# A change to a kernel

A Trainium2 kernel in raw Bass. Each change is traced through the code before it is run; then its result is given, and at the end why.

## The inputs

The reference program's inputs, by name, type and shape:

~~~text
x: float32 [4, 512, 128]
cond_1024: float32 [4, 128]
ctx_1024: float32 [4, 77, 128]
L0_xcond_attn1_wq: float32 [128, 1024]
L0_xcond_attn1_wk: float32 [128, 1024]
L0_xcond_attn1_wv: float32 [128, 1024]
L0_xcond_attn1_wo: float32 [1024, 128]
L0_xcond_attn1_bo: float32 [128]
L0_xcond_attn2_wq: float32 [128, 1024]
L0_xcond_attn2_wk: float32 [128, 1024]
L0_xcond_attn2_wv: float32 [128, 1024]
L0_xcond_attn2_wo: float32 [1024, 128]
L0_xcond_attn2_bo: float32 [128]
L0_xcond_ff_w1: float32 [128, 1024]
L0_xcond_ff_b1: float32 [1024]
L0_xcond_ff_w2: float32 [512, 128]
L0_xcond_ff_b2: float32 [128]
L0_xcond_norm1_w: float32 [128, 256]
L0_xcond_norm1_b: float32 [256]
L0_xcond_norm2_w: float32 [128, 256]
L0_xcond_norm2_b: float32 [256]
L0_xcond_norm3_w: float32 [128, 256]
L0_xcond_norm3_b: float32 [256]
L0_ffn_ln_g: float32 [128]
L0_ffn_ln_b: float32 [128]
L0_ffn_Wq: float32 [128, 1024]
L0_ffn_Wk: float32 [128, 1024]
L0_ffn_Wv: float32 [128, 1024]
L0_ffn_q_scale: float32 [16, 1, 64]
L0_ffn_k_scale: float32 [16, 1, 64]
L0_ffn_Wo: float32 [1024, 128]
L0_ffn_gate_w: float32 [128, 8]
L0_ffn_gate_b: float32 [8]
L0_ffn_w1: float32 [8, 128, 512]
L0_ffn_b1: float32 [8, 512]
L0_ffn_w2: float32 [8, 512, 128]
L0_ffn_b2: float32 [8, 128]
L1_xcond_W: float32 [128, 128]
L1_xcond_kernel: float32 [256, 384]
L1_xcond_recurrent_kernel: float32 [128, 384]
L1_xcond_bias: float32 [384]
L1_ffn_gate_w: float32 [8, 128]
L1_ffn_w1: float32 [8, 128, 512]
L1_ffn_w2: float32 [8, 512, 128]
~~~

## The kernel

This version passes the check below. Parts that the changes do not touch are left out, as marked.

~~~python
import math
from contextlib import ExitStack
import concourse.bass as bass
from concourse import mybir
F32 = mybir.dt.float32
BF16 = mybir.dt.bfloat16
U32 = mybir.dt.uint32
ALU = mybir.AluOpType
ACT = mybir.ActivationFunctionType
AX = mybir.AxisListType
P = 128
B = 4
S = 512
NT = S // P
CTX = 77
# ... lines 16 to 25 left out
GATE_C, GATE_ALL = 34, 98
# ... lines 27 to 34 left out
CHUNK = 8
# ... lines 36 to 38 left out
def layer_norm(nc, ln, name, src, eps_sb, ident, rows_out=None, cols_out=None, scale=None, shift=None,
               add_to=None, gain_rows=None, bias_rows=None, per=NT, at=0, ahead=None):
    n_tiles = B * per
    with ExitStack() as ctx:
        def sb(n, shape):
            return ctx.enter_context(nc.sbuf_tensor(f"{name}_{n}", shape, F32))
# ... lines 45 to 80 left out
        def _(act):
            wait(act, "aggr", 1)
            act.activation(std[:], mv[:, :, 1], ACT.Sqrt, bias=eps_sb).then_inc(ln["sqrt"].sem, 1)
            if cols_out is not None:
                for b in range(B):
                    wait(act, "turned", b + 1)
                    act.activation(cols_out(b), tp[b][:, 0:per * P], ACT.Identity, bias=shift(b), scale=scale(b))
# ... lines 88 to 107 left out
def attention(nc, spent, name, h_cols, y, wqkv, wo, weights, ident, out_bias=None, masks=None, norm=None, q_scale=1.0, on_pool=None, then=None):
    causal = masks is not None
    U = 2 * NT
# ... lines 111 to 118 left out
    with ExitStack() as ctx:
        def sb(n, shape, dt=F32):
            return ctx.enter_context(nc.sbuf_tensor(f"{name}_{n}", shape, dt))
# ... lines 122 to 129 left out
        negmax, total, rtotal = sb("negmax", [P, U]), sb("total", [P, U]), sb("rtotal", [P, U])
# ... lines 131 to 142 left out
        eps, cols_out, scale, shift = then
# ... lines 144 to 277 left out
        def _(act):
            act.preload_act_table_set("natural_log_exp_and_others")
            def take_qk(it):
                if norm is None:
                    wait_positive(act, s_pq, it + 1)
                    act.activation(q_sb[:], sc[0][:], ACT.Copy, scale=q_scale).then_inc(s_qe, 1)
                    wait_positive(act, s_pk, it + 1)
                    act.activation(k_sb[:], sc[1][:], ACT.Copy).then_inc(s_ke, 1)
# ... lines 286 to 289 left out
            def norms(it):
                for i in range(2):
                    wait_positive(act, s_ss, it * 2 + i + 1)
                    wait_positive(act, (s_qe, s_ke)[i], it)
                    act.activation(rnorm[:, i, :], sc[2 + i][:], ACT.Ln, bias=eps_l2[i],
                                   scale=(q_scale ** -2, 1.0)[i]).then_inc(s_ln, 1)
                    wait_positive(act, s_ln, it * 2 + i + 1)
                    act.activation(rnorm[:, i, :], rnorm[:, i, :], ACT.Exp, scale=-0.5).then_inc(s_rn, 1)
            def exponentials(it, u):
                wait_positive(act, s_max, it * U + u + 1)
                act.activation(probs[:, u % 4, 0:keys(u // 2)], sc[u % 4][:, 0:keys(u // 2)], ACT.Exp,
                               bias=negmax[:, u:u + 1], accum_out=total[:, u:u + 1]).then_inc(s_exp, 1)
            def take_turned(it, u):
                wait_positive(act, s_pt, it * U + u + 1)
                act.activation(probs_t[:, u % 4, 0:ktiles(u // 2), :],
                               pt[u % 2][:, 0:ktiles(u // 2) * P].rearrange("p (t q) -> p t q", q=P),
                               ACT.Copy).then_inc(s_pte, 1)
            def take_v(it):
                wait_positive(act, s_pv, it + 1)
                act.activation(v_sb[:], vb[:].rearrange("p (t d) -> p t d", d=P), ACT.Copy).then_inc(s_ve, 1)
# ... lines 310 to 344 left out
            for b in range(B):
                act.wait_ge(s_nturn, b + 1)
                act.activation(cols_out(b), sc[b][:], ACT.Identity, bias=shift(b), scale=scale(b))
        @block.vector
        def _(dve):
# ... lines 350 to 353 left out
            def normalise(it, u):
                wait_positive(dve, s_exp, it * U + u + 1)
                dve.reciprocal(rtotal[:, u:u + 1], total[:, u:u + 1]).then_inc(s_rt, 1)
                wait_positive(dve, s_rt, it * U + u + 1)
                row = probs[:, u % 4, 0:keys(u // 2)]
                dve.tensor_scalar(row, row, rtotal[:, u:u + 1], None, ALU.mult).then_inc(s_pn, 1)
# ... lines 360 to 429 left out
def first_causal(nc, spent, name, h_cols, y, wqkv, wo, weights, ident, masks, norm, q_scale, kc, vc):
# ... lines 431 to 435 left out
    with ExitStack() as ctx:
        def sb(n, shape, dt=F32):
            return ctx.enter_context(nc.sbuf_tensor(f"{name}_{n}", shape, dt))
# ... lines 439 to 446 left out
        negmax, total, rtotal = sb("negmax", [P, 2 * B]), sb("total", [P, 2 * B]), sb("rtotal", [P, 2 * B])
# ... lines 448 to 544 left out
        def _(act):
# ... lines 546 to 551 left out
            def norms(it):
                for i in range(2):
                    act.wait_ge(s_ss, it * 2 + i + 1)
                    wait_positive(act, (s_qe, s_ke)[i], it)
                    act.activation(rnorm[:, i, :], ss[:], ACT.Ln, bias=eps_l2[i], scale=(q_scale ** -2, 1.0)[i]).then_inc(s_ln, 1)
                    act.wait_ge(s_ln, it * 2 + i + 1)
                    act.activation(rnorm[:, i, :], rnorm[:, i, :], ACT.Exp, scale=-0.5).then_inc(s_rn, 1)
            def exponentials(it, j):
# ... lines 560 to 562 left out
                for b in range(B):
                    u = j * B + b
                    act.activation(probs[:, j, b, :], sc[j][:, place(b)], ACT.Exp, bias=negmax[:, u:u + 1],
# ... lines 566 to 575 left out
        def _(pool):
            for it in range(NP):
                for j in range(2):
                    pool.wait_ge(s_rt, it * 2 + j + 1)
                    pool.tensor_tensor(probs[:, j, :, :], probs[:, j, :, :],
                                       rtotal[:, j * B:(j + 1) * B].rearrange("p (b a) -> p b a", a=1).broadcast_to([P, B, P]), ALU.mult)\
                        .then_inc(s_pn, 1)
        @block.vector
        def _(dve):
# ... lines 585 to 588 left out
            def reciprocals(it, j):
                dve.wait_ge(s_exp, it * 2 * B + (j + 1) * B)
                wait_positive(dve, s_pn, (it - 1) * 2 + j + 1)
                dve.reciprocal(rtotal[:, j * B:(j + 1) * B], total[:, j * B:(j + 1) * B]).then_inc(s_rt, 1)
# ... lines 593 to 645 left out
def context_attention(nc, spent, name, h_cols, y, keys, outs, s_outs, ident, out_bias, then, ahead, x, x_bias):
    H = 2 * NP
    NTT = B * NT
    HALF = H // 2 * CTX
    CHUNKS = -(-H * CTX // P)
    with ExitStack() as ctx:
        def sb(n, shape):
            return ctx.enter_context(nc.sbuf_tensor(f"{name}_{n}", shape, F32))
# ... lines 654 to 656 left out
        top, total, rtotal = sb("top", [P, 2, H // 2]), sb("total", [P, 2, H // 2]), sb("rtotal", [P, 2, H // 2])
# ... lines 658 to 663 left out
        eps, cols_out, scale, shift = then
# ... lines 665 to 731 left out
        def _(act):
            act.preload_act_table_set("natural_log_exp_and_others")
            for i in range(NTT + 2):
                if i < NTT:
                    for u in (2 * i, 2 * i + 1):
                        act.wait_ge(s_shift, u + 1)
                        wait_positive(act, s_pt, 3 * (i - 3) + 3)
                        act.activation(half_of(u), shifted[:, u % 2, :], ACT.Exp).then_inc(s_exp, 1)
                if i >= 2:
                    n = i - 2
                    for k in range(3):
                        act.wait_ge(s_pt, 3 * n + k + 1)
                        lo, hi = 4 * k, min(4 * k + 4, CHUNKS)
                        act.activation(probs_t[:, n % 2, lo:hi, :], pt[k][:, 0:(hi - lo) * P].rearrange("p (t q) -> p t q", q=P),
                                       ACT.Copy).then_inc(s_pte, 1)
            for b in range(B):
                act.wait_ge(s_nturn, b + 1)
                act.activation(cols_out(b), turned(b), ACT.Identity, bias=shift(b), scale=scale(b))
        @block.gpsimd
        def _(pool):
# ... lines 752 to 760 left out
            for u in range(2 * NTT):
# ... lines 762 to 765 left out
                pool.tensor_tensor(row, row, rtotal[:, u % 2, :].rearrange("p (h a) -> p h a", a=1).broadcast_to([P, H // 2, CTX]),
# ... lines 767 to 770 left out
        def _(dve):
# ... lines 772 to 782 left out
            def reciprocals(u):
                dve.wait_ge(s_total, u + 1)
                wait_positive(dve, s_pn, u - 1)
                dve.reciprocal(rtotal[:, u % 2, :], total[:, u % 2, :]).then_inc(s_rt, 1)
# ... lines 787 to 830 left out
def feed_forward(nc, spent, h_cols, x, y, weights):
    with ExitStack() as ctx:
        def sb(n, shape):
            return ctx.enter_context(nc.sbuf_tensor(f"ff_{n}", shape, F32))
# ... lines 835 to 862 left out
        def _(act):
            act.wait_ge(s_w, 48)
            with act.Fori(0, B) as b:
                for f in range(FC):
# ... lines 867 to 869 left out
                    act.activation(gate[:, f % 2, :], gt[f % 2][:], ACT.Gelu, bias=b1_sb[:, FC + f:FC + f + 1])\
# ... lines 871 to 888 left out
def first_experts(nc, spent, name, h_cols, acc, gates, w1, w2, weights):
    w1_sb, w2_sb, b1_sb, s_w, s_b1 = weights
    RING = len(s_w)
    with ExitStack() as ctx:
# ... lines 893 to 929 left out
        def _(act):
            act.wait_ge(s_b1, 16)
            for n in range(E * FC):
# ... lines 933 to 935 left out
                act.activation(hidden[:, e % 2, f, :], up[n % 2][:], ACT.Gelu_apprx_tanh, bias=b1_sb[:, e, f:f + 1]).then_inc(s_gelu, 1)
# ... lines 937 to 946 left out
def best_experts(nc, name, h_cols, h_rows, x, gw, ident, numbers, known, scratch, w1, w2, out, s_out):
    UNITS, RING = E * B, 8
    with ExitStack() as ctx:
        def sb(n, shape, dt=F32):
            return ctx.enter_context(nc.sbuf_tensor(f"{name}_{n}", shape, dt))
# ... lines 952 to 956 left out
        top, total, rtotal = (sb(n, [P, B]) for n in ("top", "total", "rtotal"))
# ... lines 958 to 1075 left out
        def _(act):
            act.wait_ge(s_step, 2)
            act.activation(expd[:], shifted[:], ACT.Exp).then_inc(s_exp, 1)
# ... lines 1079 to 1083 left out
        def _(dve):
# ... lines 1085 to 1113 left out
            dve.reciprocal(rtotal[:], total[:]).then_inc(s_step, 1)
            dve.wait_ge(s_step, 4)
            dve.tensor_tensor(probs[:], expd[:], spread_of(rtotal), ALU.mult).then_inc(s_tiles, 1)
# ... lines 1117 to 1156 left out
def gating(nc, name, h_cols, gates, gw, gb_rows, ident, acc, b2, per=NT):
    NTT = B * per
    with ExitStack() as ctx:
        def sb(n, shape):
            return ctx.enter_context(nc.sbuf_tensor(f"{name}_{n}", shape, F32))
# ... lines 1162 to 1167 left out
        top, total, rtotal = sb("top", [P, NTT]), sb("total", [P, NTT]), sb("rtotal", [P, NTT])
# ... lines 1169 to 1189 left out
        def _(act):
            act.wait_ge(s_step, 3)
            act.activation(expd[:], shifted[:], ACT.Exp).then_inc(s_exp, 1)
        @block.vector
        def _(dve):
# ... lines 1195 to 1202 left out
            if gb_rows is not None:
                bias = gb_rows.rearrange("p (a e) -> p a e", a=1).broadcast_to([P, NTT, E])
                mine(dve.tensor_tensor(logits[:], raw, bias, ALU.add))
# ... lines 1206 to 1213 left out
            mine(dve.reciprocal(rtotal[:], total[:]))
            dve.tensor_tensor(g3, expd[:], spread(rtotal[:]), ALU.mult).then_inc(s_g, 1)
            dve.wait_ge(s_tp, 1)
            for b in range(B):
                last = dve.tensor_copy(gates_t[:, b * per * P:(b + 1) * per * P], tp[b][0:E, 0:per * P])
            last.then_inc(s_ev, 1)
            dve.wait_ge(s_mm, 1)
            for b in range(B):
                dve.tensor_copy(acc[:, b * NT:b * NT + per, :], tp[b][:, 0:per * P].rearrange("p (t d) -> p t d", d=P))
def recurrence_tables(nc, name, ctx_t, ctx_k, w_t, k_ctx, bias_rows, is_key, score_w, gate_w):
    with ExitStack() as ctx:
        s_mm = ctx.enter_context(nc.semaphore(f"{name}_mm"))
        ps = [ctx.enter_context(nc.psum_tensor(f"{name}_ps{i}", [P, BANK], F32)) for i in range(4)]
        block = ctx.enter_context(nc.Block())
        @block.tensor
        def _(pe):
            pe.matmul(ps[0][:, 0:B * CPAD], w_t, ctx_t, start=True, stop=True).then_inc(s_mm, 1)
            for k in range(3):
                pe.matmul(ps[1 + k][:, 0:3 * P], ctx_k[:, k * P:(k + 1) * P], k_ctx, start=True, stop=True)\
                  .then_inc(s_mm, 1)
        @block.vector
        def _(dve):
            dve.wait_ge(s_mm, 1)
            dve.tensor_copy(score_w, ps[0][:, 0:B * CPAD])
            for k in range(3):
                dve.wait_ge(s_mm, 2 + k)
                by_chunk = gate_w[:, k, :].rearrange("p (c g) -> p c g", c=4)
                bias = bias_rows.rearrange("p (c g) -> p c g", c=4)
                product = ps[1 + k][:, 0:3 * P].rearrange("p (c g) -> p c g", c=4)
                dve.scalar_tensor_tensor(out=by_chunk[:, :, 0:32], in0=bias[:, :, 0:32], scalar=is_key[:, k:k + 1],
                                         in1=product[:, :, 0:32], op0=ALU.mult, op1=ALU.add)
                dve.scalar_tensor_tensor(out=by_chunk[:, :, GATE_C:GATE_ALL], in0=bias[:, :, 32:96], scalar=is_key[:, k:k + 1],
                                         in1=product[:, :, 32:96], op0=ALU.mult, op1=ALU.add)
                dve.tensor_copy(by_chunk[:, :, 32:GATE_C], is_key[:, k:k + 1].rearrange("p (a b) -> p a b", a=1).broadcast_to([P, 4, 2]))
def recurrence(nc, x_t, score_w, gate_w, h_w, x_w, h0_t, spare, x_products, later):
    with ExitStack() as ctx:
        def sb(n, w, dt=F32):
            return ctx.enter_context(nc.sbuf_tensor(f"gru_{n}", [P, w], dt))
        def pb(n):
            return ctx.enter_context(nc.psum_tensor(f"gru_{n}", [P, BANK], F32))
        def sem(n):
            return ctx.enter_context(nc.semaphore(f"gru_{n}"))
        def tile(n, *shape):
            return ctx.enter_context(nc.sbuf_tensor(f"bg_{n}", [P, *shape], F32))
        def late_sem(n):
            return ctx.enter_context(nc.semaphore(f"bg_{n}"))
# ... lines 1260 to 1271 stand in the diff
        ps_s, ps_r, ps_total = ps_sr[:, 0:CTX + 1], ps_sr[:, P:P + GATE_C], ps_sr[:, P + 32:P + 33]
# ... lines 1273 to 1281 stand in the diff
        w1, b1, w2, wqkv, wo, kc, vc, masks, qk_gain, gw, gb_rows, b2 = (later[n] for n in (
            "w1", "b1", "w2", "wqkv", "wo", "kc", "vc", "masks", "qk_gain", "gate_w", "gate_b_rows", "b2"))
        bk_in, bk_pair, bk_turn, bk_out = pb("bg_in"), [pb("bg_pair0"), pb("bg_pair1")], pb("bg_turn"), pb("bg_out")
        RING = 3
        w1_sb, w2_sb, b1_sb = tile("w1", RING, FC * P), tile("w2", RING, FC, P), tile("b1", E, FC)
        u, sq, hid = tile("u", 3, S), tile("sq", 2, S), tile("hid", 3, S)
        half_gates = tile("half_gates", B * NT * E)
        s_w = [late_sem(f"w{i}") for i in range(RING)]
        s_b1, s_up, s_bu, s_bsq, s_poly, s_arg, s_bth, s_hid, s_down, s_acc, s_most = (
            late_sem(n) for n in ("b1", "up", "u", "sq", "poly", "arg", "th", "hid", "down", "acc", "most"))
        xn = tile("xn", B, P)
        stats, mv, var, rstd, nshift, power = (tile(n, *k) for n, k in (
            ("stats", (B, 6)), ("mv", (B, 2)), ("var", (B,)), ("rstd", (B,)), ("shift", (B,)), ("power", (B,))))
        logits, shifted, expd, gate = (tile(n, B, E) for n in ("logits", "shifted", "expd", "gate"))
        LISTS, UNITS, ROUNDS = NT - 1, E * B, TOPK // 8
        choice_probs, choice_shifted = (sq[:, 0, LISTS * UNITS * i:LISTS * UNITS * (i + 1)].rearrange("p (t e) -> p t e", e=E) for i in range(2))
        choice_top, choice_sum, choice_rsum = (sq[:, 1, LISTS * B * i:LISTS * B * (i + 1)] for i in range(3))
        ranked = [u[0:UNITS, i, 0:LISTS * P] for i in range(2)]
        best, best_up, places_up = (hid[0:UNITS, 0, TOPK * i:TOPK * (i + 1)] for i in range(3))
        places = ctx.enter_context(nc.sbuf_tensor("bg_places", [UNITS, TOPK], U32))
        s_hturn, s_hadd, s_jcols, s_clogits, s_cstep, s_cexp, s_cturn, s_cbest, s_cplaces, s_crev, s_clists, s_ctaken = (
            late_sem(n) for n in ("hturn", "hadd", "jcols", "clogits", "cstep", "cexp", "cturn", "cbest", "cplaces", "crev", "clists", "ctaken"))
        known_gate, known_token = later["known"]
        top, gsum, rgsum = (tile(n, B) for n in ("top", "gsum", "rgsum"))
        gates_t = ctx.enter_context(nc.sbuf_tensor("bg_gates_t", [E, B * P], F32))
        s_stat, s_aggr, s_rstd, s_norm, s_gain, s_shift, s_x, s_turn, s_cols, s_xt = (
            late_sem(n) for n in ("stat", "aggr", "rstd", "norm", "gain", "shift", "x", "turn", "cols", "xt"))
        s_lg, s_gstep, s_gexp, s_gate, s_gt, s_gte, s_b2, s_y = (
            late_sem(n) for n in ("lg", "gstep", "gexp", "gate", "gt", "gte", "b2", "y"))
        wa_sb, wo_sb = tile("wa", 2, 3, P), tile("wo", 2, P)
        qk_sq, ss, rn, rows = tile("qk_sq", 4, HD), tile("ss", 4), tile("rn", 4), tile("rows", 2 * P)
        q_sb, k_own, v_own = tile("q", P), tile("k_own", P), tile("v_own", 4, P)
        probs, o_sb = tile("probs", 2, S), tile("o", P)
        amax, asum, arsum, q_gain10, inverse = tile("amax", 2), tile("asum", 2), tile("arsum", 2), tile("q_gain10", NP), tile("inverse", 1)
        s_wa, s_wo = ([late_sem(f"{n}{i}") for i in range(2)] for n in ("wa", "wo"))
        (s_pj, s_asq, s_ss, s_av, s_rn, s_rows, s_qkt, s_aq, s_asc, s_amax, s_aexp, s_art, s_apn, s_apt, s_apte, s_val, s_oe, s_awo, s_add) = (
            late_sem(n) for n in ("pj", "asq", "ss", "av", "rn", "rows", "qkt", "aq", "asc", "amax", "aexp", "art", "apn", "apt", "apte",
                                  "val", "oe", "awo", "add"))
        block = ctx.enter_context(nc.Block())
        n_init = 15
        history = x_t
        C, U = E * FC, NP * B
        PACE = {1: 2, 2: 2, 3: 3}
        STAGES = {2: {"project": 0, "squares": 0, "take_v": 1, "sums": 1, "rows": 2, "turn": 2, "take_qk": 2, "scores": 3,
# ... lines 1326 to 1385 left out
        def from_rows(t):
            return t % P >= CHUNK
# ... lines 1388 to 1406 left out
        def _(sp):
# ... lines 1408 to 1417 left out
            def store_rows(g, b, n):
                sp.wait_ge(s_xrow, n + 1)
                sp.dma_start(x_products[g * P + CHUNK:(g + 1) * P, b, :], x_rows[0:P - CHUNK, :, :].rearrange("p c g -> p (c g)")).then_inc(s_xout, 16)
            def load_rows(k):
                sp.wait_ge(s_xout, 16 * B * (k * CHUNK // P + 1))
                sp.wait_ge(s_own, (k - 1) * CHUNK)
                for b in range(B):
                    sp.dma_start(x_in[b:P:32, k % 2, :, :], x_products[k * CHUNK:(k + 1) * CHUNK, b, :].rearrange("t (c g) -> c t g", c=4))\
# ... lines 1426 to 1433 left out
            for t in range(S):
                for g, b, n in bulk_at(t):
                    store_rows(g, b, n)
                for k in range(S // CHUNK):
                    if from_rows(k * CHUNK) and t == max((k - 1) * CHUNK, BULK[k * CHUNK // P] + B):
# ... lines 1439 to 1449 left out
        def _(pe):
# ... lines 1451 to 1558 left out
            def turn_history(g):
                pe.wait_ge(s_hist, (g + 1) * P)
# ... lines 1561 to 1599 left out
            def x_rows_of(g, b, n):
                pe.wait_ge(s_own, BULK[g] + b + 1)
                wait_positive(pe, s_xt, g)
                pe.matmul(ps_x[0:P - CHUNK, :], x_t[:].rearrange("p (t b) -> p b t", b=B)[:, b, g * P + CHUNK:(g + 1) * P], x_w.rearrange("p c g -> p (c g)"),
                          start=True, stop=True).then_inc(s_xmm, 1)
# ... lines 1605 to 1666 left out
            pe.wait_ge(s_init, n_init)
            for t in range(S):
                if t and not after_gates(t - 1):
                    pe.wait_ge(s_own, t)
                    for i in range(6):
                        fill_in(2 * P, ps_ox)
                if not from_rows(t):
                    wait_positive(pe, s_own, t)
                    wait_positive(pe, s_xt, t // P)
                    for g, b, n in bulk_at(t - 1):
                        pe.wait_ge(s_xrow, n + 1)
                    for c in range(4):
                        pe.matmul(ps_own[32 * c:32 * c + B, 0:96], x_t[:, B * t:B * (t + 1)], x_w[:, c, :], start=True, stop=False,
                                  tile_position=(0, 32 * c), skip_group_check=True)
                pe.wait_ge(s_h, t + 1)
# ... lines 1682 to 1691 left out
                for g, b, n in bulk_at(t - 1):
                    pe.wait_ge(s_xrow, n + 1)
                for c in range(4):
                    last = pe.matmul(ps_own[32 * c:32 * c + B, :], state(t), h_w[:, c, :], start=from_rows(t), stop=True,
# ... lines 1696 to 1699 left out
                gate_products(ps_r, 0, GATE_C).then_inc(s_rmm, 1)
                gate_products(ps_cz, GATE_C, GATE_ALL).then_inc(s_czmm, 1)
        @block.scalar
        def _(act):
            def unit_input(g, n, m):
# ... lines 1705 to 1708 left out
                act.activation(u[:, m % 3, :], bk_in[:], ACT.Identity, bias=b1_sb[:, n // FC, n % FC:n % FC + 1]).then_inc(s_bu, 1)
# ... lines 1710 to 1713 left out
            def tangent(g, n, m):
# ... lines 1715 to 1718 left out
                act.activation((bk_turn, bk_out)[m % 2][:], sq[:, m % 2, :], ACT.Tanh).then_inc(s_bth, 1)
            def normalise(at, norm, j):
                act.wait_ge(s_rstd, 4 * at + 4)
                act.activation(normed(norm)[:, j, :], source(norm)[:, j, :], ACT.Identity, bias=nshift[:, j:j + 1],
                               scale=rstd[:, j:j + 1]).then_inc(s_norm, 1)
            def take_rows(at, norm):
                g, which = norm
                act.wait_ge(s_turn, 1 + sum(w != "h" for _, w in NORMS[:at]))
                if which == "g":
                    act.activation(tokens[:, :, g * P:(g + 1) * P], bk_turn[:].rearrange("p (b t) -> p b t", t=P), ACT.Identity,
                                   bias=bias, scale=gain).then_inc(s_cols, 1)
                elif which == "j":
                    act.activation(tokens[:, :, g * P:(g + 1) * P], bk_turn[:].rearrange("p (b t) -> p b t", t=P), ACT.Copy).then_inc(s_jcols, 1)
                else:
                    act.activation(x_t[:].rearrange("p (t b) -> p b t", b=B)[:, :, g * P:(g + 1) * P],
                                   bk_turn[:].rearrange("p (b t) -> p b t", t=P), ACT.Copy).then_inc(s_xt, 1)
            def choice_exponentials():
                act.wait_ge(s_cstep, 2)
                act.activation(choice_probs, choice_shifted, ACT.Exp).then_inc(s_cexp, 1)
            def gate_exponentials(at, g):
                act.wait_ge(s_gstep, 6 * at + 3)
                act.activation(expd[:], shifted[:], ACT.Exp).then_inc(s_gexp, 1)
            def take_gates(at, g):
                act.wait_ge(s_gt, at + 1)
                act.activation(gates_t[:], bk_pair[1][0:E, :], ACT.Copy).then_inc(s_gte, 1)
            def take_biases(at, g):
                act.wait_ge(s_b2, at + 1)
                act.activation(own_tiles(y, g), bk_pair[1][:].rearrange("p (b d) -> p b d", d=P), ACT.Copy).then_inc(s_y, 1)
# ... lines 1747 to 1750 left out
            def take_v(g, n, m):
# ... lines 1752 to 1754 left out
                act.activation(v_own[:, m % 4, :] if g == 3 else vc[:, pair, b, g, :], bk_in[:, 2 * P:3 * P], ACT.Copy).then_inc(s_av, 1)
            def take_qk(g, n, m):
# ... lines 1757 to 1759 left out
                act.activation(k_own[:] if g == 3 else kc[:, pair, b, g * P:(g + 1) * P], qk_turned[:, P:2 * P], ACT.Copy,
                               scale=qk_gain[:, NP + pair:NP + pair + 1])
                act.activation(q_sb[:], qk_turned[:, 0:P], ACT.Copy, scale=q_gain10[:, pair:pair + 1]).then_inc(s_aq, 1)
            def exponentials(g, n, m, j):
                act.wait_ge(s_amax, 2 * m + j + 1)
                wait_positive(act, s_apt, 2 * (m - 1) + j + 1)
                act.activation(probs[:, j, 0:(g + 1) * P], bk_pair[j][:, 0:(g + 1) * P], ACT.Exp, bias=amax[:, j:j + 1],
                               accum_out=asum[:, j:j + 1]).then_inc(s_aexp, 1)
            def take_turned(g, n, m, j):
# ... lines 1769 to 1772 left out
                act.activation(turned_probs(g, m)[:, j, 0:(g + 1) * P], bk_turn[:, 0:(g + 1) * P], ACT.Copy).then_inc(s_apte, 1)
            def take_out(g, n, m):
                act.wait_ge(s_val, m + 1)
                wait_positive(act, s_awo, m)
                act.activation(o_sb[:], bk_out[:, 0:P], ACT.Copy).then_inc(s_oe, 1)
            def take_x_rows(g, b, n):
                act.wait_ge(s_xmm, n + 1)
                wait_positive(act, s_xout, 16 * n)
                act.activation(x_rows[0:P - CHUNK, :, 0:96], ps_x[0:P - CHUNK, :].rearrange("p (c g) -> p c g", c=4), ACT.Copy).then_inc(s_xrow, 1)
# ... lines 1782 to 1790 left out
                for g, n, m in units_at(t, "turned1"):
                    if PACE[g] == 2:
                        take_turned(g, n, m, 1)
                for g, n, m in units_at(t, "take_out"):
                    if PACE[g] == 2:
                        take_out(g, n, m)
                for at, norm in norms_at(t, 3):
                    normalise(at, norm, 0)
                    normalise(at, norm, 1)
                for at, g in gating_at(t, 7):
                    gate_exponentials(at, g)
                for at, g in gating_at(t, 9):
                    take_gates(at, g)
                if t == CHOICE + 3:
                    choice_exponentials()
            def after_candidate(t):
                for g, b, n in bulk_at(t):
                    take_x_rows(g, b, n)
                for g, n, m in chunks_at(t, 2):
                    tangent(g, n, m)
                for g, n, m in chunks_at(t, 0):
                    unit_input(g, n, m)
                for g, n, m in units_at(t, "squares"):
                    square_qk(g, n, m)
                for g, n, m in units_at(t, "take_v"):
                    take_v(g, n, m)
                for g, n, m in units_at(t, "take_qk"):
                    if PACE[g] == 2:
                        take_qk(g, n, m)
                for g, n, m in units_at(t, "turned0"):
                    take_turned(g, n, m, 0)
                for g, n, m in units_at(t, "turned1"):
                    if PACE[g] == 3:
                        take_turned(g, n, m, 1)
                for g, n, m in units_at(t, "take_out"):
                    if PACE[g] == 3:
                        take_out(g, n, m)
                for at, norm in norms_at(t, 3):
                    normalise(at, norm, 2)
                    normalise(at, norm, 3)
                for at, norm in norms_at(t, 4):
                    if norm[1] != "h":
                        take_rows(at, norm)
                for at, g in gating_at(t, 10):
# ... lines 1835 to 1841 stand in the diff
                act.wait_ge(s_turnedmm, t + 1)
# ... lines 1843 to 1855 stand in the diff
            def argument(g, n, m):
                pool.wait_ge(s_bsq, m + 1)
                pool.tensor_scalar(sq[:, m % 2, :], sq[:, m % 2, :], GELU_CUBE, GELU_LINEAR, ALU.mult, ALU.add).then_inc(s_poly, 1)
                pool.wait_ge(s_poly, m + 1)
                pool.tensor_tensor(sq[:, m % 2, :], sq[:, m % 2, :], u[:, m % 3, :], ALU.mult).then_inc(s_arg, 1)
            def norm_scales(at, norm):
                pool.wait_ge(s_aggr, B * at + B)
                wait_positive(pool, s_norm, B * at)
                pool.tensor_scalar(var[:], mv[:, :, 1], EPS, None, ALU.add).then_inc(s_rstd, 1)
                pool.wait_ge(s_rstd, 4 * at + 1)
                pool.tensor_tensor(rstd[:], var[:], power[:], ALU.pow).then_inc(s_rstd, 1)
                pool.wait_ge(s_rstd, 4 * at + 2)
                pool.tensor_tensor(nshift[:], mv[:, :, 0], rstd[:], ALU.mult).then_inc(s_rstd, 1)
                pool.wait_ge(s_rstd, 4 * at + 3)
                pool.tensor_scalar(nshift[:], nshift[:], -1.0, None, ALU.mult).then_inc(s_rstd, 1)
            def shift_rows(at, g):
                pool.tensor_tensor(own_tiles(x, g), own_tiles(x, g), b_rows, ALU.add).then_inc(s_shift, 1)
            def gain_rows(at, norm):
                pool.wait_ge(s_norm, B * at + B)
                pool.tensor_tensor(xn[:], xn[:], g_rows, ALU.mult).then_inc(s_gain, 1)
            def add_rows(at, norm):
                pool.wait_ge(s_gain, norm[0])
                pool.wait_ge(s_shift, norm[0])
                pool.tensor_tensor(own_tiles(x, norm[0]), own_tiles(x, norm[0]), xn[:], ALU.add).then_inc(s_x, 1)
            def qk_norms(g, n, m):
                pool.wait_ge(s_ss, m + 1)
                wait_positive(pool, s_rows, m)
                pool.tensor_scalar(ss[:], ss[:], EPS_L2, None, ALU.add).then_inc(s_rn, 1)
                pool.wait_ge(s_rn, 2 * m + 1)
                pool.tensor_tensor(rn[:], ss[:], power[:], ALU.pow).then_inc(s_rn, 1)
            def scale_probs(t, g, n, m, j):
                pool.wait_ge(s_aexp, 2 * m + j + 1)
                pool.tensor_tensor(arsum[:, j:j + 1], asum[:, j:j + 1], inverse[:, 0:1], ALU.pow).then_inc(s_art, 1)
                pool.wait_ge(s_art, 2 * m + j + 1)
                row = probs[:, j, 0:(g + 1) * P]
                pool.wait_ge(s_cin, t + 1)
                pool.tensor_scalar(row, row, arsum[:, j:j + 1], None, ALU.mult).then_inc(s_apn, 1)
            def after_history(t):
                for at, norm in norms_at(t, 4):
                    if norm[1] == "h":
                        gain_rows(at, norm)
                for at, norm in norms_at(t, 5):
                    if norm[1] == "h":
# ... lines 1899 to 1905 left out
                for j in range(2):
                    for g, n, m in units_at(t, f"scale{j}"):
# ... lines 1908 to 1910 left out
            pool.wait_ge(s_init, n_init)
            for t in range(S):
                pool.wait_ge(s_h, t + 1)
                pool.tensor_tensor(terms[:, 0:3 * B].rearrange("p (b k) -> p b k", k=3)[:, :, 1:3],
                                   state(t).rearrange("p (b a) -> p b a", a=1).broadcast_to([P, B, 2]),
                                   signs[:].rearrange("p (b k) -> p b k", k=2), ALU.mult).then_inc(s_olds, 1)
                if t:
                    pool.tensor_copy(history[:, (t - 1) * B:t * B], state(t)).then_inc(s_hist, 1)
                after_history(t)
            pool.wait_ge(s_h, S + 1)
            pool.tensor_copy(history[:, (S - 1) * B:S * B], state(S)).then_inc(s_hist, 1)
        @block.vector
        def _(dve):
# ... lines 1924 to 2066 left out
                for at, norm in norms_at(t, 0):
                    statistics(at, norm, 0)
                    statistics(at, norm, 1)
                for at, norm in norms_at(t, 1):
                    moments(at, norm, 0)
                    moments(at, norm, 1)
                for first, do in ((6, gate_bias), (7, gate_shift), (8, gate_reciprocals), (9, gate_halves)):
                    for at, g in gating_at(t, first):
                        do(at, g)
            def after_maximum(t):
                for g, n, m in chunks_at(t, 3):
                    hidden(g, n, m, 1)
                for j in range(2):
                    for g, e, m in experts_at(t, ADDING + j):
                        if e == E - 1:
                            add_expert(g, e, m, 2 * j + 1)
                for g, n, m in units_at(t, "sums"):
                    sum_squares(g, n, m)
                for g, n, m in units_at(t, "rows"):
                    scale_rows(g, n, m)
                for g, n, m in units_at(t, "add"):
                    if PACE[g] == 2:
                        add_out(g, n, m)
                for at, norm in norms_at(t, 0):
                    statistics(at, norm, 2)
                    statistics(at, norm, 3)
                for at, norm in norms_at(t, 1):
                    moments(at, norm, 2)
                    moments(at, norm, 3)
                for first, do in ((6, gate_maximum), (7, gate_sums), (8, gate_product)):
                    for at, g in gating_at(t, first):
                        do(at, g)
                for g in history_at(t, 1):
                    add_states(g)
                for at, do in ((CHOICE + 1, choice_maximum), (CHOICE + 2, choice_shift), (CHOICE + 4, choice_sums), (CHOICE + 5, choice_reciprocals),
                               (CHOICE + 6, choice_product), (CHOICE + 8, take_choice), (TURN + 1, take_lists)):
                    if t == at:
                        do()
                for step, do in enumerate((round_maximum, round_replace, round_index)):
                    for r in round_at(t, step):
                        do(r)
                if REVERSE <= t < REVERSE + 8:
                    reverse_eights(t - REVERSE)
# ... lines 2110 to 2116 stand in the diff
            dve.memset(signs[:, 0:2 * B:2], -1.0)
            dve.memset(signs[:, 1:2 * B:2], 1.0).then_inc(s_init, 1)
            dve.memset(fill[:], 1.0).then_inc(s_init, 1)
            dve.memset(ps_ox[:], 0.0).then_inc(s_init, 1)
            dve.memset(spare[:, 0:2 * CHUNK * P + 4 * P], 0.0).then_inc(s_init, 1)
            dve.memset(ps_tc[:, 0:P], -1e30)
            dve.memset(ps_tc[:, P:BANK], 0.0).then_inc(s_init, 1)
            dve.memset(ps_sr[:, 0:P + 32], 0.0)
            dve.memset(ps_sr[:, P + 32:BANK], 1.0).then_inc(s_init, 1)
            dve.memset(own[:], 0.0).then_inc(s_init, 1)
            halved = h_w[:, :, 32:64]
            dve.tensor_scalar(h_w[:, :, 96:P], h_w[:, :, 96:P], 0.5, None, ALU.mult).then_inc(s_init, 1)
            dve.tensor_scalar(halved, halved, 0.5, None, ALU.mult).then_inc(s_init, 1)
            dve.wait_ge(s_init, n_init)
            dve.wait_ge(s_load, 16)
            dve.tensor_copy(state(0), h0[:]).then_inc(s_h, 1)
            for t in range(S):
                before_maximum(t)
                dve.wait_ge(s_score, t + 1)
                dve.tensor_reduce(negmax[:], ps_s[:, 0:CTX], axis=AX.X, op=ALU.max, negate=True).then_inc(s_max, 1)
                after_maximum(t)
                dve.wait_ge(s_ownmm, t + 1)
# ... lines 2139 to 2168 stand in the diff
def add_history(nc, x, history, ident):
    with ExitStack() as ctx:
        s_tp = ctx.enter_context(nc.semaphore("hist_tp"))
        tp = ctx.enter_context(nc.psum_tensor("hist_tp", [P, S], F32))
        block = ctx.enter_context(nc.Block())
        by_batch = history.rearrange("p (t b) -> p b t", b=B)
        @block.tensor
        def _(pe):
            for b in range(B):
                last = pe.transpose(tp[:, b * P:(b + 1) * P], by_batch[:, b, (NT - 1) * P:S], ident)
            last.then_inc(s_tp, 1)
        @block.vector
        def _(dve):
            dve.wait_ge(s_tp, 1)
            rows = x[:].rearrange("p (b t) d -> p b t d", t=NT)[:, :, NT - 1, :]
            dve.tensor_tensor(rows, rows, tp[:].rearrange("p (b d) -> p b d", d=P), ALU.add)
def norm_twice(nc, spent, name, x, eps_twice, ident, cols_out, gain, bias, ahead):
    n_tiles = B * NT
    with ExitStack() as ctx:
        def sb(n, shape):
            return ctx.enter_context(nc.sbuf_tensor(f"{name}_{n}", shape, F32))
        def sem(n):
            return cleared(nc, spent, f"{name}_{n}")
        stats, mv = sb("stats", [P, n_tiles, 6]), sb("mv", [P, n_tiles, 2])
        std, rstd, xn = sb("std", [P, n_tiles]), sb("rstd", [P, n_tiles]), sb("xn", [P, n_tiles, P])
        tp = [ctx.enter_context(nc.psum_tensor(f"{name}_tp{b}", [P, S], F32)) for b in range(B)]
        s_stats, s_aggr, s_sqrt, s_rstd, s_xn, s_turned = (sem(n) for n in ("stats", "aggr", "sqrt", "rstd", "xn", "turned"))
        block = ctx.enter_context(nc.Block())
        @block.sync
        def _(sp):
            ahead(sp)
        @block.vector
        def _(dve):
            for i in range(n_tiles):
                last = dve.bn_stats(stats[:, i, :], x[:, i, :])
            last.then_inc(s_stats, 1)
            dve.wait_ge(s_stats, 1)
            for i in range(n_tiles):
                last = dve.bn_aggr(mv[:, i, :], stats[:, i, :])
            last.then_inc(s_aggr, 1)
            dve.wait_ge(s_sqrt, 1)
            dve.reciprocal(rstd[:], std[:]).then_inc(s_rstd, 1)
            dve.wait_ge(s_rstd, 1)
# ... lines 2212 to 2223 left out
        def _(act):
            act.wait_ge(s_aggr, 1)
            act.activation(std[:], mv[:, :, 1], ACT.Sqrt, bias=eps_twice, scale=1.0 + EPS).then_inc(s_sqrt, 1)
            for b in range(B):
                act.wait_ge(s_turned, b + 1)
                act.activation(cols_out(b), tp[b][:], ACT.Identity, bias=bias(b), scale=gain(b))
def front(nc, spent, x, y, cols_out, eps, ident, s_late, n_late, narrow, columns, tables, ahead):
# ... lines 2231 to 2233 left out
    with ExitStack() as ctx:
        def sb(n, shape):
            return ctx.enter_context(nc.sbuf_tensor(f"front_{n}", shape, F32))
# ... lines 2237 to 2304 left out
        def _(act):
            def take_columns(b):
                act.wait_ge(s_turned, b + 1)
                act.wait_ge(s_columns, 1)
                act.activation(cols_out(b), tp[b % 2][:], ACT.Identity, bias=columns_of[:, B + b:B + b + 1],
                               scale=columns_of[:, b:b + 1]).then_inc(s_cols, 1)
            act.wait_ge(s_aggr, 1)
            act.activation(std[:, 0, :], mv[:, :, 1], ACT.Sqrt, bias=eps[0]).then_inc(s_sqrt, 1)
            act.activation(std[:, 1, :], mv[:, :, 1], ACT.Sqrt, bias=eps[1], scale=1.0 + EPS).then_inc(s_sqrt, 1)
            for pair in range(NP):
                act.wait_ge(s_k, pair + 1)
                wait_positive(act, s_a, 2 * pair - 2)
                act.activation(k_sb[:, pair % 2, :, :], by_key(pk), ACT.Copy, scale=q_scale).then_inc(s_kt, 1)
# ... lines 2318 to 2321 left out
                for j in range(2):
                    act.activation(raw[:, :, 2 * pair + j, :], po[j][0:CTX, :].rearrange("p (b n) -> p b n", n=P), ACT.Copy).then_inc(s_ot, 1)
# ... lines 2324 to 2362 left out
def program(nc, a, out):
    with ExitStack() as ctx:
        def sb(n, shape, dt=F32):
            return ctx.enter_context(nc.sbuf_tensor(n, shape, dt))
# ... lines 2367 to 2417 left out
        gain, bias = (lambda b: c["ln_cols"][:, 0:1]), (lambda b: c["ln_cols"][:, 1:2])
# ... lines 2419 to 2443 left out
        scale, shift = columns_of(1)
        attention(nc, spent, "self", h_cols, y, a["wqkv1"], a["wo1"], weights, ident, out_bias=c["bo1_rows"], q_scale=HD ** -0.5, on_pool=read_outs,
                  then=(EPS, by_batch, scale, shift))
# ... lines 2447 to 2454 left out
        scale, shift = columns_of(2)
        context_attention(nc, spent, "cross", h_cols, y, cross_keys, cross_outs, s_outs, ident, c["bo2_rows"], (EPS, by_batch, scale, shift), load_ff, x,
# ... lines 2457 to 2463 left out
        with ExitStack() as own:
            kc = own.enter_context(nc.sbuf_tensor("keys", [P, NP, B, 3 * P], F32))
            vc = own.enter_context(nc.sbuf_tensor("values", [P, NP, B, 3, P], F32))
            first = own.enter_context(ExitStack())
            weights = pair_weights("causal")
            norm_twice(nc, spent, "ln_ef", x, c["eps"][:, 5:6], ident, by_batch, gain, bias, load_first(weights, a["wqkv3"], a["wo3"]))
# ... lines 2470 to 2473 left out
            moe = own.enter_context(ExitStack())
# ... lines 2475 to 2483 left out
            layer_norm(nc, ln, "ln_g", y, eps, ident, scale=gain, shift=bias, per=HEAD, cols_out=lambda b: h_cols[:, b * S:b * S + HEAD * P],
# ... lines 2485 to 2492 left out
            x_t = own.enter_context(nc.sbuf_tensor("x_t", [P, S * B], F32))
            score_w = own.enter_context(nc.sbuf_tensor("score_w", [P, B, CPAD], F32))
            gate_w = own.enter_context(nc.sbuf_tensor("ctx_gate_w", [P, 3, 4 * GATE_ALL], F32))
            x_by_batch = x_t[:].rearrange("p (t b) -> p b t", b=B)
            layer_norm(nc, ln, "ln_i", x, eps, ident, scale=one, shift=zero, per=1,
# ... lines 2498 to 2502 left out
            later = {"h_cols": h_cols[:], "x": x, "y": y, "g_rows": g_rows[:, 0:B, :],
                     "b_rows": b_rows[:, 0:B, :], "gain": c["ln_cols"][:, 0:1], "bias": c["ln_cols"][:, 1:2], "ident": ident,
# ... lines 2505 to 2512 left out
        layer_norm(nc, ln, "ln_j", x, eps, ident, rows_out=last_tiles, cols_out=lambda b: h_cols[:, (b + 1) * S - P:(b + 1) * S], scale=one, shift=zero,
# ... lines 2514 to 2580 left out
~~~

## The check

Each version is built for the chip and then run in the instruction-level simulator with its race detector on. The run must end, and the outputs must be finite and agree with the reference within bounds. A version can fail by a data race, a semaphore race, a deadlock, NaN or inf, wrong values, a read of memory that it has not written, or a refusal by the build. The simulator fills memory that was never written with NaN and refuses most reads of bytes that still belong to an earlier tile. The race detector takes semaphore waits and drains, with what follows from them, as order. Queue order serves between TensorE's matmuls and transposes, except in the row-tile case below; on another engine it does not order a compute instruction's write after an earlier compute instruction's read, whatever the distance. It also counts as data races, when nothing orders them, two engines on one PSUM bank and 32-partition quadrant, reads included; two matmuls from different row tiles of one tiling mode into one bank and quadrant; and two Pool instructions in which different Q7 cores both read or both write the same 16 partitions, the cores being counted from each operand's start partition. A wait on an engine's compute instruction covers its earlier compute instructions. Most reads of SBUF or PSUM bytes last written under another tensor's name are refused, padding included.

## Change 1, to the kernel above

~~~diff
--- before.py
+++ after.py
@@ -1260,12 +1260,14 @@
         h0, states = sb("h0", B), sb("states", 2 * 3 * B)
         p_t = sb("p_t", 3 * B)
         negmax, rtotal = sb("negmax", 1), sb("rtotal", 1)
-        own = sb("own", 5 * 64)
-        pre_r, th_r, c_in = sb("pre_r", 32), sb("th_r", 64), sb("c_in", 64)
-        c_and_z, pre_z = own[:, 193:320:2], own[:, 257:320:2]
+        own = sb("own", P)
+        pre_r, gate_rows, gate_cols, c_in = sb("pre_r", 32), sb("gate_rows", 96), sb("gate_cols", 192), sb("c_in", 2 * B)
+        th_r, c_and_z = gate_rows[:, 0:32], gate_rows[:, 32:96]
+        gates_turned, own_turned = gate_cols[:, 1:192:2], gate_cols[:, 64:128:2]
+        r_cols, c_cols, z_cols = gate_cols[:, 0:2 * B], gate_cols[:, 64:64 + 2 * B], gate_cols[:, 129:129 + 2 * B:2]
         x_in = spare[:, 0:2 * CHUNK * P].rearrange("p (k t g) -> p k t g", k=2, t=CHUNK)
         x_rows = spare[:, 2 * CHUNK * P:2 * CHUNK * P + 4 * P].rearrange("p (c g) -> p c g", c=4)
-        th_z, th_z_t, cand, factors, terms = sb("th_z", 32), sb("th_z_t", 32), sb("cand", 32), sb("factors", 3 * B), sb("terms", 96)
+        th_z, factors, terms = sb("th_z", B), sb("factors", 3 * B), sb("terms", 3 * B)
         signs = sb("signs", 2 * B)
         fill = sb("fill", 2 * P, BF16)
         ps_sr, ps_tc, ps_ox = pb("ps_sr"), pb("ps_tc"), pb("ps_ox")
@@ -1273,9 +1275,9 @@
         ps_t, ps_cz = ps_tc[:, 0:3 * B], ps_tc[:, P:P + 64]
         ps_own, ps_x = ps_ox[:, 0:P], ps_ox[:, P:4 * P]
         (s_init, s_load, s_table, s_score, s_turnedmm, s_ownmm, s_rmm, s_czmm, s_max, s_exp, s_rt, s_own, s_prer, s_thr, s_precz,
-         s_thz, s_cin, s_cand, s_tz, s_onez, s_tc, s_h, s_olds, s_hist, s_xmm, s_xrow, s_xout) = (
+         s_thz, s_cin, s_cand, s_hcols, s_gcols, s_onez, s_h, s_olds, s_hist, s_xmm, s_xrow, s_xout) = (
             sem(n) for n in ("init", "load", "table", "score", "turnedmm", "ownmm", "rmm", "czmm", "max", "exp", "rt", "own",
-                             "prer", "thr", "precz", "thz", "cin", "cand", "tz", "onez", "tc", "h", "olds", "hist", "xmm", "xrow", "xout"))
+                             "prer", "thr", "precz", "thz", "cin", "cand", "hcols", "gcols", "onez", "h", "olds", "hist", "xmm", "xrow", "xout"))
         s_xin = [sem(f"xin{i}") for i in range(2)]
         h_cols, x, y, g_rows, b_rows, gain, bias, ident = (later[n] for n in (
             "h_cols", "x", "y", "g_rows", "b_rows", "gain", "bias", "ident"))
@@ -1835,7 +1837,7 @@
                     take_biases(at, g)
             act.wait_ge(s_init, n_init)
             act.wait_ge(s_b1, 16)
-            act.activation(cand[:], th_r[:, 0:32], ACT.Exp).then_inc(s_table, 1)
+            act.activation(th_z[:], signs[:, 0:B], ACT.Exp).then_inc(s_table, 1)
             act.wait_ge(s_table, 1)
             for t in range(S):
                 act.wait_ge(s_max, t + 1)
@@ -1843,13 +1845,11 @@
                 act.activation(p_t[:], ps_t, ACT.Exp, bias=negmax[:, 0:1]).then_inc(s_exp, 1)
                 after_exp(t)
                 act.wait_ge(s_prer, t + 1)
-                act.activation(th_r[:, 1:64:2], pre_r[:], ACT.Tanh, scale=0.5).then_inc(s_thr, 1)
-                act.wait_ge(s_precz, t + 1)
-                act.activation(th_z[:], pre_z, ACT.Tanh, scale=0.5).then_inc(s_thz, 1)
+                act.activation(th_r, pre_r[:], ACT.Tanh, scale=0.5).then_inc(s_thr, 1)
+                act.wait_ge(s_gcols, t + 1)
+                act.activation(th_z[:], z_cols, ACT.Tanh, scale=0.5).then_inc(s_thz, 1)
                 act.wait_ge(s_cin, t + 1)
-                act.activation(cand[:], c_in[:, 1:64:2], ACT.Tanh).then_inc(s_cand, 1)
-                act.wait_ge(s_tz, t + 1)
-                act.activation(factors[:, 2:3 * B:3], th_z_t[:, 0:B], ACT.Copy, bias=0.5, scale=-0.5).then_inc(s_onez, 1)
+                act.activation(terms[:, 0:3 * B:3], c_in[:, 1:2 * B:2], ACT.Tanh).then_inc(s_cand, 1)
                 after_candidate(t)
         @block.gpsimd
         def _(pool):
@@ -2110,7 +2110,7 @@
             dve.memset(power[:], -0.5).then_inc(s_init, 1)
             dve.memset(inverse[:], -1.0).then_inc(s_init, 1)
             dve.tensor_scalar(q_gain10[:], qk_gain[:, 0:NP], QK_SCALE, None, ALU.mult).then_inc(s_init, 1)
-            dve.memset(th_r[:], 0.0).then_inc(s_init, 1)
+            dve.memset(gate_cols[:], 0.0).then_inc(s_init, 1)
             dve.memset(terms[:], 0.0).then_inc(s_init, 1)
             dve.memset(factors[:, 0:3 * B:3], 0.0)
             dve.memset(factors[:, 1:3 * B:3], 1.0).then_inc(s_init, 1)
@@ -2139,30 +2139,32 @@
                 if from_rows(t):
                     k = t // CHUNK
                     dve.wait_ge(s_xin[k % 2], 16 * B * sum(from_rows(i * CHUNK) for i in range(k % 2, k + 1, 2)))
-                    dve.tensor_tensor(own[:, 0:256:2], ps_own, x_in[:, k % 2, t % CHUNK, :], ALU.add).then_inc(s_own, 1)
+                    dve.tensor_tensor(own[:], ps_own, x_in[:, k % 2, t % CHUNK, :], ALU.add).then_inc(s_own, 1)
                 else:
-                    dve.tensor_copy(own[:, 0:256:2], ps_own).then_inc(s_own, 1)
+                    dve.tensor_copy(own[:], ps_own).then_inc(s_own, 1)
                 dve.wait_ge(s_rmm, t + 1)
                 dve.reciprocal(rtotal[:], ps_total).then_inc(s_rt, 1)
                 dve.wait_ge(s_rt, t + 1)
                 dve.wait_ge(s_own, t + 1)
-                dve.scalar_tensor_tensor(out=pre_r[:], in0=ps_r[:, 0:32], scalar=rtotal[:, 0:1], in1=own[:, 0:64:2],
+                dve.scalar_tensor_tensor(out=pre_r[:], in0=ps_r[:, 0:32], scalar=rtotal[:, 0:1], in1=own[:, 0:32],
                                          op0=ALU.mult, op1=ALU.add).then_inc(s_prer, 1)
                 dve.wait_ge(s_czmm, t + 1)
-                dve.scalar_tensor_tensor(out=c_and_z, in0=ps_cz, scalar=rtotal[:, 0:1], in1=own[:, 64:192:2],
+                dve.scalar_tensor_tensor(out=c_and_z, in0=ps_cz, scalar=rtotal[:, 0:1], in1=own[:, 32:96],
                                          op0=ALU.mult, op1=ALU.add).then_inc(s_precz, 1)
-                dve.wait_ge(s_thr, t + 1)
-                dve.wait_ge(s_precz, t + 1)
-                dve.tensor_tensor_scan(c_in[:], th_r[:], own[:, 192:256], 0.0, ALU.mult, ALU.add).then_inc(s_cin, 1)
-                dve.wait_ge(s_thz, t + 1)
                 dve.wait_ge(s_olds, t + 1)
                 if t:
                     dve.wait_ge(s_hist, t)
-                dve.transpose(th_z_t[:], th_z[:]).then_inc(s_tz, 1)
+                dve.transpose(own_turned, own[:, 96:P]).then_inc(s_hcols, 1)
+                dve.wait_ge(s_precz, t + 1)
+                dve.wait_ge(s_thr, t + 1)
+                dve.transpose(gates_turned, gate_rows[:]).then_inc(s_gcols, 1)
+                dve.wait_ge(s_hcols, t + 1)
+                dve.wait_ge(s_gcols, t + 1)
+                dve.tensor_tensor_scan(c_in[:], r_cols, c_cols, 0.0, ALU.mult, ALU.add).then_inc(s_cin, 1)
+                dve.wait_ge(s_thz, t + 1)
+                dve.tensor_scalar(factors[:, 2:3 * B:3], th_z[:], -0.5, 0.5, ALU.mult, ALU.add).then_inc(s_onez, 1)
+                dve.wait_ge(s_onez, t + 1)
                 dve.wait_ge(s_cand, t + 1)
-                dve.transpose(terms[:, 0:96:3], cand[:]).then_inc(s_tc, 1)
-                dve.wait_ge(s_tc, t + 1)
-                dve.wait_ge(s_onez, t + 1)
                 at = (t + 1) % 2 * 3 * B
                 dve.tensor_tensor_scan(states[:, at:at + 3 * B], factors[:], terms[:, 0:3 * B], 0.0, ALU.mult, ALU.add)\
                    .then_inc(s_h, 1)
~~~

### Trace

1. The diff, in order:
- Hunk 1: `own` shrinks from 320 to 128 columns. `gate_rows` (96) and `gate_cols` (192) are new, with views `th_r`, `c_and_z`, `gates_turned`, `own_turned`, `r_cols`, `c_cols`, `z_cols`. `c_in` becomes 8 wide, `th_z` 4, `terms` 12. `th_z_t` and `cand` go.
- Hunk 2: `s_tz` and `s_tc` go; `s_hcols` and `s_gcols` come.
- Hunk 3: the table warm-up writes `th_z` from `signs`.
- Hunk 4: ACT's steps; the Copy into `factors` goes, and the candidate tanh writes `terms`.
- Hunk 5: the init memset now fills `gate_cols`.
- Hunk 6: DVE's step body is reordered, with transposes before the scan.

2. Index values. `own` element i used to sit at column 2i and now sits at i. Old `own[:, 64:192:2]` is elements 32 to 95, now `own[:, 32:96]`. Old `own[:, 0:64:2]` is 0 to 31, now `own[:, 0:32]`. The even columns 192 to 254 were elements 96 to 127, now `own[:, 96:P]`. `ps_own` is 128 wide, so both write forms fit `own[:]`.

3. Does the turned layout pair the right terms? `gates_turned` is columns 1, 3, ..., 191, 96 of them. Rows' block 0 (`th_r`) lands at 1..63, block 1 (candidate) at 65..127, block 2 (z) at 129..191. `own_turned` is 64, 66, ..., 126, 32 of them. With B = 4, `r_cols` is columns 0..7: zeros at 0, 2, 4, 6 and r at 1, 3, 5, 7. `c_cols` is 64..71: own at even places, candidate at odd. The scan gives own at place 0, then r·own + c at place 1; the zero at place 2 restarts it. `c_in[:, 1:2 * B:2]` picks places 1, 3, 5, 7. This is the former row arithmetic on batch columns. `z_cols` is 129, 131, 133, 135. It agrees.

4. Does a 96-column transpose keep its blocks in place? The Trainium skill's VectorE page says the engine turns 32x32 blocks independently, so each of the 4 by 3 blocks stays where it is: partition 32c+b, column j becomes 32c+j, column b. That is where the old code got `terms` and `th_z_t`. The old transpose into `terms[:, 0:96:3]` had a strided fp32 output as well, on the same engine and memory.

5. Who writes the bytes first read? `gate_cols` is fully zeroed under its own name, and its increment replaces that of `th_r`, so `n_init = 15` still matches. Even columns 0 to 62 are never written later: `own_turned` begins at 64, and the gates take odd columns. `gate_rows` has no memset, but ACT fills 0:32 from the full `pre_r` and DVE fills 32:96, over 128 partitions, before the transpose. `pre_r` draws on `ps_sr` and `own`, both initialised in all partitions, and `rtotal` on a column set to 1.0 there. The warm-up reads `signs`, written before `s_init` reaches 15. `terms` is memset and its 12 columns cover every scan read.

6. Read-after-write on DVE in step 0. The `own` read follows `wait_ge(s_own, 1)`. The gates transpose follows `s_precz` >= 1 and `s_thr` >= 1. The scan follows `s_hcols` >= 1 and `s_gcols` >= 1. ACT reads `z_cols` after `s_gcols` >= 1. The state scan follows `s_onez` >= 1, now DVE's own increment, and `s_cand` >= 1. Each new consumer has its producer's count.

7. Write after an earlier read, middle trip t = 200, where DVE's queue order does not serve.
- `gate_cols` is rewritten by both transposes. The scan at 199 read it, and ACT waited on that through `s_cin` >= 200 before its tanh, whose `s_cand` >= 200 DVE waited on. ACT's read of `z_cols` closes through `s_thz` >= 200.
- `gate_rows`: DVE's transpose at 199 is closed by its own `s_gcols` >= 200 wait. ACT's write of `th_r` follows `s_prer` >= 201, later on DVE.
- `own`: read by the turn at 199, closed by `s_hcols` >= 200; the other readers precede waits on `s_precz` and, via `s_thr`, `s_prer`.
- `factors`: the state scan at 199 sets `s_h` to 200 + 1; Pool waits for 201 before `s_olds` 201, which DVE awaits before writing `factors`.
- `c_in`: ACT's read closes through `s_cand`. `th_z`: ACT's rewrite follows `s_gcols` >= 201, which covers the earlier `tensor_scalar`.

8. Could ACT's write of `terms` meet Pool? Pool writes columns 1 and 2 of each triple, ACT column 0. Even taken as one range, Pool's write gives `s_olds` t+1, DVE waits on it before the gates transpose and the scan, and ACT waits on `s_cin` t+1. The state scan at t-1 precedes that `s_cin` too. Pool's next write waits on `s_h`, which follows `s_cand`. Ordered both ways.

9. Does the earlier `s_olds` wait make a cycle? DVE now waits for `s_olds` t+1 before raising `s_cin` t+1. Pool reaches it after `after_history(t-1)`, where the printed `scale_probs` waits for `s_cin`, t at the latest, already given in step t-1. ACT's `after_exp(t)` is reached before this point and its `after_candidate(t-1)` earlier still. Inside step t: ACT gives `s_thr` on `s_prer`, DVE gives `s_gcols`, then `s_cin` with no need of `s_thz`, and ACT follows with `s_thz` and `s_cand`. At t = 0 the `s_hist` wait is skipped; at t = 511 it needs 511 copies, which Pool made by step 511. The call of `scale_probs` stands in left-out lines.

10. Semaphores and names. `s_onez` has one incrementer, DVE, in place of ACT; `s_hcols` and `s_gcols` each have DVE alone. No printed line still uses `s_tz`, `s_tc`, `cand` or `th_z_t`; left-out lines cannot be checked.

11. Operands and values. The two scan inputs start at partition 0, so the quadrant rule holds. All new operands are SBUF fp32. `factors` is -0.5·tanh + 0.5, the former Copy with scale -0.5 and bias 0.5. The touched buffers shrink from 640 to 440 columns.

12. Weighing: no fault was met. The riskiest new access is the rewriting of `gate_cols` at t+1 against the input scan and ACT's `z_cols` read; `dve.wait_ge(s_cand, t + 1)` and `dve.wait_ge(s_thz, t + 1)` close it. Some doubt rests on the left-out lines and the wider transpose. The forecast is that it passes.

Verdict before the run: it passes the check (chance of passing: 86 in 100).

### Result

The version passed the check. It also gave the right result on a Trainium2 chip.

## Why change 1 passed

A near version failed with a data race:

~~~text
RaceCondition: Single-core race (core 0)
WRITE(gru_own) without proper synchronization with prior op READ(gru_own) which is Activation instruction #904, but this WRITE is only synchronized with Activation instructions through #903.
Prior Instruction I-41469 : ACT Activation wait:S[bg_b1]>=16 out=[dt.float32@gru_th_z_set:[[4, 128], [1, 4]]] in=[dt.float32@gru_own_set:[[128, 128], [1, 4]], 0, 1, 0] func=ActivationFunctionType.Exp  update:S[gru_table]++1
Current Instruction I-52880 : DVE TensorCopy wait:S[gru_ownmm]>=1 out=[dt.float32@gru_own_set:[[128, 128], [1, 128]]] in=[dt.float32@gru_ps_ox_set:[[512, 128], [1, 128]]]  update:S[gru_own]++1
~~~

From that version to this one:

~~~diff
--- before.py
+++ after.py
@@ -1838,5 +1838,5 @@
             act.wait_ge(s_init, n_init)
             act.wait_ge(s_b1, 16)
-            act.activation(th_z[:], own[:, 0:B], ACT.Exp).then_inc(s_table, 1)
+            act.activation(th_z[:], signs[:, 0:B], ACT.Exp).then_inc(s_table, 1)
             act.wait_ge(s_table, 1)
             for t in range(S):
~~~

One place that is easy to break is the table warm-up, since the change removes its old target `cand` and leaves its old source `th_r`, now a view of `gate_rows`, without a memset. It now runs `act.activation(th_z[:], signs[:, 0:B], ACT.Exp)`. In the printed lines `signs` is written only by the init memsets, and `act.wait_ge(s_init, n_init)` orders those before the read. No later write can then meet it.

The near version read `own[:, 0:B]` there. Its message names that read as I-41469 (#904) and the DVE copy I-52880 as the later write, known to be ordered only through Activation #903. That write is `dve.tensor_copy(own[:], ps_own)` at t = 0, which waits for `s_ownmm`. In the printed lines only ACT waits for `s_table`, and DVE's `s_rmm` wait comes after the write. The check's text and the message give the rule: a write needs a wait that covers the other engine's earlier read.

Before the change the source was `th_r`, which after the init only ACT rewrote, behind `act.wait_ge(s_table, 1)`. The new target `th_z` is again rewritten only by ACT, behind that wait. In the steady loop `s_cand`, `s_thz`, `s_hcols`, `s_gcols` and `s_olds` help to order the reuse of the step's buffers, `s_olds` that of `factors`.

The trace in hindsight. The forecast was right. Steps 6 to 8 decided it: the counts for `gate_cols`, `gate_rows`, `own`, `factors` and `terms` recount correctly, `s_h` = 201 included, and so do step 11's 640 and 440 columns.

The gap is in the warm-up. Step 5 tests only that `signs` is written before it is read; no step asks whether a later write could meet that read, and step 7 takes t = 200 for `own`, where the near version's fault at t = 0 cannot show. Steps 9 and 10 rested partly on left-out lines. The result settles their doubts for the simulator, and the chip run settles the wider transpose's values.

To carry over. To carry over: when a change moves a one-off warm-up read to another buffer, check the later writes of that buffer, by the reading engine too, as well as the initial write: a wait or a drain, or what follows from them, must order each such write after the read, unless nothing writes the buffer again.
